# Sum phase of the second graph layer: the lane constant that the one-hot masks are compared with is kept in PSUM

A Trainium2 kernel in raw Bass, reviewed for correctness before it was run.

## The reference

~~~python
import numpy as np
import jax
import jax.numpy as jnp
def _softmax(x, axis=-1):
    return jax.nn.softmax(x, axis=axis)
def _gelu(x):
    return jax.nn.gelu(x, approximate=True)
def _silu(x):
    return jax.nn.silu(x)
def _sigmoid(x):
    return jax.nn.sigmoid(x)
def _layernorm(x, axis=-1, eps=1e-05):
    m = jnp.mean(x, axis=axis, keepdims=True)
    v = jnp.var(x, axis=axis, keepdims=True)
    return (x - m) / jnp.sqrt(v + eps)
def _scatter_add(tgt, idx, src, axis=0):
    return tgt.at[idx].add(src)
def _segment_sum(src, seg, n):
    return jax.ops.segment_sum(src, seg, n)
kernel_name = 'mk_gnn_ffn_d2_gnn_r32_c00cdd'
def setup_inputs(seed: int=0):
    np.random.seed(seed)
    _w = jnp.asarray
    def _rec_inputs():
        import jax
        import jax.numpy as jnp
        _gk = jax.random.key(seed)
        x = -0.0002117 + 1 * jax.random.normal(jax.random.fold_in(_gk, 1), (3125, 256), jnp.float32)
        src = jax.random.randint(jax.random.fold_in(_gk, 2), (50000,), 0, 3125, jnp.int32)
        dst = jax.random.randint(jax.random.fold_in(_gk, 3), (50000,), 0, 3125, jnp.int32)
        _o = jnp.argsort(dst, stable=True)
        src = src[_o]
        dst = dst[_o]
        return (x, src, dst)
    x, src, dst = _rec_inputs()
    def _L0_gnn_setup():
        import jax, jax.numpy as jnp
        import numpy as np
        N_NODES = 3125
        N_EDGES = 50000
        D_IN = 256
        HEADS = 8
        D_HEAD = 32
        NEG_SLOPE = 0.2
        BN_EPS = 1e-05
        key = jax.random.key(seed)
        ks = jax.random.split(key, 8)
        x = jax.random.normal(ks[0], (N_NODES, D_IN), dtype=jnp.float32)
        edge_index = jax.random.randint(ks[1], (2, N_EDGES), 0, N_NODES, dtype=jnp.int32)
        W = jax.random.normal(ks[2], (D_IN, HEADS * D_HEAD), dtype=jnp.float32) / np.sqrt(D_IN)
        att_src = jax.random.normal(ks[3], (HEADS, D_HEAD), dtype=jnp.float32) / np.sqrt(D_HEAD)
        att_dst = jax.random.normal(ks[4], (HEADS, D_HEAD), dtype=jnp.float32) / np.sqrt(D_HEAD)
        bias = jax.random.normal(ks[5], (HEADS * D_HEAD,), dtype=jnp.float32) * 0.01
        gamma = jnp.ones((HEADS * D_HEAD,), dtype=jnp.float32)
        beta = jnp.zeros((HEADS * D_HEAD,), dtype=jnp.float32)
        return {'x': x, 'edge_index': edge_index, 'W': W, 'att_src': att_src, 'att_dst': att_dst, 'bias': bias, 'gamma': gamma, 'beta': beta}
    _L0_gnn_all = _L0_gnn_setup()
    _L0_gnn_in = {k: v for k, v in _L0_gnn_all.items() if k in ('W', 'att_src', 'att_dst', 'bias', 'gamma', 'beta')}
    del _L0_gnn_all
    def _L0_ffn_setup():
        import jax, jax.numpy as jnp
        import numpy as np
        N_EXPERTS = 8
        TOP_K = 2
        key = jax.random.key(seed)
        ks = jax.random.split(key, 5)
        B, T, C, E, H = (8, 64, 256, 8, 682)
        scale = 1.0 / np.sqrt(C)
        return {'x': jax.random.normal(ks[0], (B, T, C), dtype=jnp.float32), 'router_w': jax.random.normal(ks[1], (E, C), dtype=jnp.float32) * scale, 'w1': jax.random.normal(ks[2], (E, H, C), dtype=jnp.float32) * scale, 'w2': jax.random.normal(ks[3], (E, C, H), dtype=jnp.float32) * (1.0 / np.sqrt(H)), 'w3': jax.random.normal(ks[4], (E, H, C), dtype=jnp.float32) * scale}
    _L0_ffn_all = _L0_ffn_setup()
    _L0_ffn_in = {k: v for k, v in _L0_ffn_all.items() if k in ('router_w', 'w1', 'w2', 'w3')}
    del _L0_ffn_all
    def _L1_gnn_setup():
        import jax, jax.numpy as jnp
        import numpy as np
        N_NODES = 3125
        N_EDGES = 50000
        IN_DIM = 256
        OUT_DIM = 256
        key = jax.random.key(seed)
        k1, k2, k3 = jax.random.split(key, 3)
        x = jax.random.normal(k1, (N_NODES, IN_DIM), dtype=jnp.float32)
        limit = 0.1 * np.sqrt(6.0 / (IN_DIM + OUT_DIM))
        W = jax.random.uniform(k2, (OUT_DIM, IN_DIM), dtype=jnp.float32, minval=-limit, maxval=limit)
        b = jnp.zeros((OUT_DIM,), dtype=jnp.float32)
        edge_index = jax.random.randint(k3, (2, N_EDGES), 0, N_NODES, dtype=jnp.int64)
        return {'x': x, 'W': W, 'b': b, 'edge_index': edge_index}
    _L1_gnn_all = _L1_gnn_setup()
    _L1_gnn_in = {k: v for k, v in _L1_gnn_all.items() if k in ('W', 'b')}
    del _L1_gnn_all
    def _L1_ffn_setup():
        import jax, jax.numpy as jnp
        import numpy as np
        DIM = 256
        H = 8
        D = 64
        G = 64
        INNER = H * D
        SCALE = D ** (-0.5)
        key = jax.random.key(seed)
        ks = jax.random.split(key, 12)
        B, N = (4, 512)
        x = jax.random.normal(ks[0], (B, N, DIM), dtype=jnp.float32)
        s = lambda fan_in: 1.0 / np.sqrt(fan_in)
        W_fx = jax.random.normal(ks[1], (DIM, INNER), dtype=jnp.float32) * s(DIM)
        b_fx = jnp.zeros((INNER,), dtype=jnp.float32)
        W_x = jax.random.normal(ks[2], (DIM, INNER), dtype=jnp.float32) * s(DIM)
        b_x = jnp.zeros((INNER,), dtype=jnp.float32)
        A = jax.random.normal(ks[3], (G, D), dtype=jnp.float32)
        Q, _ = jnp.linalg.qr(A.T)
        W_slice = Q[:, :G].astype(jnp.float32)
        b_slice = jnp.zeros((G,), dtype=jnp.float32)
        W_q = jax.random.normal(ks[4], (D, D), dtype=jnp.float32) * s(D)
        W_k = jax.random.normal(ks[5], (D, D), dtype=jnp.float32) * s(D)
        W_v = jax.random.normal(ks[6], (D, D), dtype=jnp.float32) * s(D)
        W_out = jax.random.normal(ks[7], (INNER, DIM), dtype=jnp.float32) * s(INNER)
        b_out = jnp.zeros((DIM,), dtype=jnp.float32)
        temperature = jnp.ones((1, H, 1, 1), dtype=jnp.float32) * 0.5
        return {'x': x, 'W_fx': W_fx, 'b_fx': b_fx, 'W_x': W_x, 'b_x': b_x, 'W_slice': W_slice, 'b_slice': b_slice, 'W_q': W_q, 'W_k': W_k, 'W_v': W_v, 'W_out': W_out, 'b_out': b_out, 'temperature': temperature}
    _L1_ffn_all = _L1_ffn_setup()
    _L1_ffn_in = {k: v for k, v in _L1_ffn_all.items() if k in ('W_fx', 'b_fx', 'W_x', 'b_x', 'W_slice', 'b_slice', 'W_q', 'W_k', 'W_v', 'W_out', 'b_out', 'temperature')}
    del _L1_ffn_all
    return {'x': x, 'src': src, 'dst': dst, 'L0_gnn_W': _L0_gnn_in['W'], 'L0_gnn_att_src': _L0_gnn_in['att_src'], 'L0_gnn_att_dst': _L0_gnn_in['att_dst'], 'L0_gnn_bias': _L0_gnn_in['bias'], 'L0_gnn_gamma': _L0_gnn_in['gamma'], 'L0_gnn_beta': _L0_gnn_in['beta'], 'L0_ffn_router_w': _L0_ffn_in['router_w'], 'L0_ffn_w1': _L0_ffn_in['w1'], 'L0_ffn_w2': _L0_ffn_in['w2'], 'L0_ffn_w3': _L0_ffn_in['w3'], 'L1_gnn_W': _L1_gnn_in['W'], 'L1_gnn_b': _L1_gnn_in['b'], 'L1_ffn_W_fx': _L1_ffn_in['W_fx'], 'L1_ffn_b_fx': _L1_ffn_in['b_fx'], 'L1_ffn_W_x': _L1_ffn_in['W_x'], 'L1_ffn_b_x': _L1_ffn_in['b_x'], 'L1_ffn_W_slice': _L1_ffn_in['W_slice'], 'L1_ffn_b_slice': _L1_ffn_in['b_slice'], 'L1_ffn_W_q': _L1_ffn_in['W_q'], 'L1_ffn_W_k': _L1_ffn_in['W_k'], 'L1_ffn_W_v': _L1_ffn_in['W_v'], 'L1_ffn_W_out': _L1_ffn_in['W_out'], 'L1_ffn_b_out': _L1_ffn_in['b_out'], 'L1_ffn_temperature': _L1_ffn_in['temperature']}
def reference(x, src, dst, L0_gnn_W, L0_gnn_att_src, L0_gnn_att_dst, L0_gnn_bias, L0_gnn_gamma, L0_gnn_beta, L0_ffn_router_w, L0_ffn_w1, L0_ffn_w2, L0_ffn_w3, L1_gnn_W, L1_gnn_b, L1_ffn_W_fx, L1_ffn_b_fx, L1_ffn_W_x, L1_ffn_b_x, L1_ffn_W_slice, L1_ffn_b_slice, L1_ffn_W_q, L1_ffn_W_k, L1_ffn_W_v, L1_ffn_W_out, L1_ffn_b_out, L1_ffn_temperature):
    import jax
    import jax.numpy as jnp
    def _L0_gnn_ref(x, edge_index, W, att_src, att_dst, bias, gamma, beta):
        import jax, jax.numpy as jnp
        import numpy as np
        N_NODES = 3125
        N_EDGES = 50000
        D_IN = 256
        HEADS = 8
        D_HEAD = 32
        NEG_SLOPE = 0.2
        BN_EPS = 1e-05
        N = x.shape[0]
        H, D = att_src.shape
        xh = (x @ W).reshape(N, H, D)
        a_src = jnp.einsum('nhd,hd->nh', xh, att_src)
        a_dst = jnp.einsum('nhd,hd->nh', xh, att_dst)
        loops = jnp.arange(N, dtype=edge_index.dtype)
        src = jnp.concatenate([edge_index[0], loops])
        dst = jnp.concatenate([edge_index[1], loops])
        e = jax.nn.leaky_relu(a_src[src] + a_dst[dst], NEG_SLOPE)
        m = jax.ops.segment_max(e, dst, num_segments=N)
        e = jnp.exp(e - m[dst])
        denom = jax.ops.segment_sum(e, dst, num_segments=N)
        alpha = e / denom[dst]
        msg = xh[src] * alpha[:, :, None]
        out = jax.ops.segment_sum(msg, dst, num_segments=N).reshape(N, H * D) + bias
        mean = jnp.mean(out, axis=0)
        var = jnp.var(out, axis=0)
        out = (out - mean) * jax.lax.rsqrt(var + BN_EPS) * gamma + beta
        return out + x
    def _L0_ffn_ref(x, router_w, w1, w2, w3):
        import jax, jax.numpy as jnp
        import numpy as np
        N_EXPERTS = 8
        TOP_K = 2
        B, T, C = x.shape
        flat = x.reshape(-1, C)
        logits = flat @ router_w.T
        probs = jax.nn.softmax(logits, axis=-1)
        topk_probs, topk_idx = jax.lax.top_k(probs, TOP_K)
        topk_probs = topk_probs / (jnp.sum(topk_probs, axis=-1, keepdims=True) + 1e-09)
        onehot = jax.nn.one_hot(topk_idx, N_EXPERTS, dtype=flat.dtype)
        gates = jnp.einsum('nk,nke->ne', topk_probs, onehot)
        h1 = jnp.einsum('nc,ehc->neh', flat, w1)
        h3 = jnp.einsum('nc,ehc->neh', flat, w3)
        h = jax.nn.silu(h1) * h3
        y = jnp.einsum('neh,ech->nec', h, w2)
        out = jnp.einsum('ne,nec->nc', gates, y)
        return out.reshape(B, T, C)
    def _L1_gnn_ref(x, W, b, edge_index):
        import jax, jax.numpy as jnp
        import numpy as np
        N_NODES = 3125
        N_EDGES = 50000
        IN_DIM = 256
        OUT_DIM = 256
        num_nodes = x.shape[0]
        src, tgt = (edge_index[0], edge_index[1])
        xt = jnp.einsum('ni,oi->no', x, W) + b
        out = jax.ops.segment_sum(xt[src], tgt, num_segments=num_nodes)
        deg = jax.ops.segment_sum(jnp.ones_like(tgt, dtype=x.dtype), tgt, num_segments=num_nodes)
        out = out / (deg + 1.0)[:, None]
        return out
    def _L1_ffn_ref(x, W_fx, b_fx, W_x, b_x, W_slice, b_slice, W_q, W_k, W_v, W_out, b_out, temperature):
        import jax, jax.numpy as jnp
        import numpy as np
        DIM = 256
        H = 8
        D = 64
        G = 64
        INNER = H * D
        SCALE = D ** (-0.5)
        B, N, _ = x.shape
        fx_mid = (x @ W_fx + b_fx).reshape(B, N, H, D).transpose(0, 2, 1, 3)
        x_mid = (x @ W_x + b_x).reshape(B, N, H, D).transpose(0, 2, 1, 3)
        temp = jnp.clip(temperature, 0.1, 5.0)
        slice_weights = jax.nn.softmax((x_mid @ W_slice + b_slice) / temp, axis=-1)
        slice_norm = slice_weights.sum(axis=2)
        slice_token = jnp.einsum('bhnc,bhng->bhgc', fx_mid, slice_weights)
        slice_token = slice_token / (slice_norm[..., None] + 1e-05)
        q = slice_token @ W_q
        k = slice_token @ W_k
        v = slice_token @ W_v
        attn = jax.nn.softmax(jnp.einsum('bhgc,bhkc->bhgk', q, k) * SCALE, axis=-1)
        out_slice = jnp.einsum('bhgk,bhkc->bhgc', attn, v)
        out_x = jnp.einsum('bhgc,bhng->bhnc', out_slice, slice_weights)
        out_x = out_x.transpose(0, 2, 1, 3).reshape(B, N, INNER)
        return out_x @ W_out + b_out
    edge_index = jnp.stack([src, dst])
    x = x + _L0_gnn_ref(_layernorm(x, axis=-1), edge_index, L0_gnn_W, L0_gnn_att_src, L0_gnn_att_dst, L0_gnn_bias, L0_gnn_gamma, L0_gnn_beta)
    x = x + _L0_ffn_ref(_layernorm(x, axis=-1)[None], L0_ffn_router_w, L0_ffn_w1, L0_ffn_w2, L0_ffn_w3)[0]
    x = x + _L1_gnn_ref(_layernorm(x, axis=-1), L1_gnn_W, L1_gnn_b, edge_index)
    x = x + _L1_ffn_ref(_layernorm(x, axis=-1)[None], L1_ffn_W_fx, L1_ffn_b_fx, L1_ffn_W_x, L1_ffn_b_x, L1_ffn_W_slice, L1_ffn_b_slice, L1_ffn_W_q, L1_ffn_W_k, L1_ffn_W_v, L1_ffn_W_out, L1_ffn_b_out, L1_ffn_temperature)[0]
    return x
_drawn_inputs = setup_inputs
def setup_inputs(seed=0):
    import zlib
    import numpy as np
    out = dict(_drawn_inputs(seed))
    spreads = {'L0_gnn_gamma': (1.0, 0.2),
     'L0_gnn_beta': (0.0, 0.1),
     'L1_gnn_b': (0.0, 0.1),
     'L1_ffn_b_fx': (0.0, 0.1),
     'L1_ffn_b_x': (0.0, 0.8),
     'L1_ffn_b_slice': (0.0, 0.8),
     'L1_ffn_b_out': (0.0, 0.1),
     'L1_ffn_temperature': (0.5, 0.6)}
    factors = {'L0_gnn_bias': 8.0,
     'L1_gnn_W': 5.22,
     'L1_ffn_W_x': 8.0,
     'L1_ffn_W_slice': 8.0,
     'L1_ffn_W_q': 8.0,
     'L1_ffn_W_k': 8.0}
    for name, (base, spread) in spreads.items():
        noise = np.random.default_rng([zlib.crc32(name.encode()), seed]).standard_normal(out[name].shape)
        drawn = base * np.exp(spread * noise) if base else spread * noise
        out[name] = jnp.asarray(drawn.astype(out[name].dtype))
    for name, factor in factors.items():
        out[name] = (out[name] * factor).astype(out[name].dtype)
    return out
~~~

## The kernel before

This version passed the check below.

Parts that the change does not touch are left out, as marked.

~~~python
from contextlib import ExitStack
import numpy as np
import concourse.bass as bass
from concourse import mybir
F32 = mybir.dt.float32
F32R = mybir.dt.float32r
I32 = mybir.dt.int32
U32 = mybir.dt.uint32
ALU = mybir.AluOpType
ACT = mybir.ActivationFunctionType
AX = mybir.AxisListType.X
N, C, E = 3125, 256, 50000
P, NT = 125, 25
TB = 5
H, D = 8, 32
EP = 128
ET = 392
SB = 14
NB = ET // SB
Q, J = 98, 4
XW = C + H
RW = C + 2 * H
NO_ROW = ET * EP
NO_CHAIN = ET
BIG = 3e38
EPS = 1e-5
# ... lines 27 to 38 left out
class Kernel:
# ... lines 40 to 43 left out
    def sb(self, name, shape, dt=F32, ctx=None):
        return (ctx or self.ctx).enter_context(self.nc.sbuf_tensor(name, shape, dt))
    def sem(self, name):
        s = self.nc.semaphore(name)
# ... lines 48 to 51 left out
    def gather_sem(self, name):
        return self.ctx.enter_context(self.nc.semaphore(name))
# ... lines 54 to 63 left out
    def dram(self, name, shape, dt=F32):
        return self.nc.dram_tensor(name, shape, dt, kind=SCRATCH).ap()
SCRATCH = "Internal"
def setup(k):
    k.ps = [k.ctx.enter_context(k.nc.psum_tensor(f"bank{i}", [128, 512], F32)) for i in range(8)]
# ... lines 69 to 101 left out
def first_phase(k):
    nc, st = k.nc, k.steps
    ctx = ExitStack()
    with ctx:
# ... lines 106 to 126 left out
        zeros = sb("zeros", [Q, J * EP])
        zeroed, cleared = k.sem("zeroed"), k.sem("cleared")
        mark = sb("mark", [1, 1])
        w_in, att_in = k.sem("w_in"), k.sem("att_in")
# ... lines 131 to 152 left out
        def _(sp):
# ... lines 154 to 158 left out
            for h in range(H):
                sp.dma_start(k.adst_edge.rearrange("(q m) h -> q (m h)", q=Q)[:, h * J * EP:(h + 1) * J * EP], zeros[:, :]).then_inc(cleared, 16)
            sp.wait_ge(edges_f, 1)
            sp.dma_start(k.dst_pad.rearrange("(q e) -> q e", q=Q), dstq[:, :]).then_inc(pad_out, 16)
# ... lines 163 to 166 left out
            sp.dma_start(end_t[:, :], k.start_tab[1:N + 1].rearrange("(t p) -> t p", p=P)).then_inc(ends_in, 16)
            sp.wait_ge(cleared, 16 * H)
            sp.wait_ge(out_done, 32)
        @block.scalar
# ... lines 171 to 396 left out
R = 4
def rows_slots(k, name, width, slots, ctx):
    return [(k.sb(f"{name}_rows{s}", [EP, SB, width], F32, ctx), k.gather_sem(f"{name}_rows_in{s}")) for s in slots]
def edge_phase(k, name, table, weighted, here):
# ... lines 401 to 404 left out
    BK = 7
    rows, rows_in = zip(*k.slots)
    with ctx:
# ... lines 408 to 423 left out
        maxima_made, maxima_turned, maxima_in, less_max = sem("maxima_made"), sem("maxima_turned"), sem("maxima_in"), sem("less_max")
        weights_made, messages, sums, taken = sem("weights_made"), sem("messages"), sem("sums"), sem("taken")
        block = ctx.enter_context(nc.Block())
        @block.sync
# ... lines 428 to 452 left out
        def _(pool):
            def gather(b, s):
                pool.wait_ge(sums, b * SB + SB)
                nc.gpsimd.tensor_copy(ix[s][:, :], k.src_e[:, bass.ds(b * SB, SB)]).then_inc(ix_made, 1)
                pool.wait_ge(ix_made, b + 1 - here)
# ... lines 458 to 467 left out
        def _(dve):
            v, me = nc.vector, st["dve"]
            dve.sem_inc(same_made, 1)
            with dve.Fori(0, NB // R) as i:
                if weighted:
                    me.loop(i, 2 * R)
                for s in range(R):
                    b = i * R + s
                    dve.wait_ge(dstb_in[s % 2], 16 * (R // 2) * i + 16 * (s // 2) + 16)
                    dve.wait_ge(sums, b * SB + SB * (R - 1))
                    v.tensor_tensor(same[s % 2][:, :, :], dstb[s % 2][:, :].rearrange("p (t e) -> p t e", t=SB),
                                    k.dst_e[:, bass.ds(b * SB, SB)].rearrange("p (t a) -> p t a", a=1).to_broadcast([EP, SB, EP]),
# ... lines 480 to 483 left out
                        v.tensor_scalar(mask8[:, m, :, :], mask[:, bass.ds(b * SB, SB)].rearrange("p (t a) -> p t a", a=1).to_broadcast([EP, SB, H]),
                                        1.0, None, ALU.mult)
                    dve.wait_ge(rows_in[s], 16 * SB * i + 16 * SB)
                    me(dve, v.tensor_tensor(logit0[:, :, :], rows[s][:, :, C:C + H], k.adst_e[:, bass.ds(b * SB, SB), :], ALU.add))
                    v.scalar_tensor_tensor(out=logit[:, :, :], in0=logit0[:, :, :], scalar=0.2, in1=logit0[:, :, :], op0=ALU.mult, op1=ALU.max).then_inc(logits_made, 1)
                    dve.wait_ge(masks_in, b + 1)
                    me(dve, v.tensor_tensor_scan(running[:, :], masks[:, 0:EP], k.ps[0][0:SB * H, 0:EP], -BIG, ALU.add, ALU.max))
                    v.tensor_tensor_scan(maxima[:, ::-1], masks[:, EP:2 * EP][:, ::-1], running[:, ::-1], -BIG, ALU.add, ALU.max).then_inc(maxima_made, 1)
                    dve.wait_ge(maxima_in, b + 1)
                    v.tensor_tensor(shifted[:, :, :], logit[:, :, :], outs[s % 2][:, :, C + H:RW], ALU.subtract).then_inc(less_max, 1)
                    dve.wait_ge(weights_made, b + 2)
                    for half in range(2):
                        t0, t1 = half * SB // 2, (half + 1) * SB // 2
                        f = rows[s][:, t0:t1, 0:C].rearrange("p t (h d) -> p t h d", h=H)
                        v.tensor_tensor(f, f, rows[s][:, t0:t1, C:C + H].rearrange("p t (h a) -> p t h a", a=1).to_broadcast([EP, SB // 2, H, D]),
                                        ALU.mult).then_inc(messages, 1)
                if weighted:
                    me.end(NB // R)
        @block.tensor
        def _(pe):
            pe.sem_inc(sums, R * SB)
            with pe.Fori(0, NB // R) as i:
                for s in range(R):
                    b = i * R + s
                    if weighted:
                        pe.wait_ge(logits_made, b + 1)
                        pe.wait_ge(weights_made, b + 1)
                        nc.tensor.transpose(k.ps[0][0:SB * H, 0:EP], logit[:, :, :].rearrange("p t h -> p (t h)"), k.ident[:, :])
                        for m in range(2):
                            mm = nc.tensor.transpose(k.ps[0][0:SB * H, EP * (m + 1):EP * (m + 2)], mask8[:, m, :, :].rearrange("p t h -> p (t h)"), k.ident[:, :])
                        mm.then_inc(logits_turned, 1)
                        pe.wait_ge(maxima_made, b + 1)
                        nc.tensor.transpose(k.ps[0][:, 384:384 + SB * H], maxima[:, :], k.ident[0:SB * H, 0:SB * H]).then_inc(maxima_turned, 1)
                    pe.wait_ge(same_made, b + 2)
                    if not weighted:
                        pe.wait_ge(rows_in[s], 16 * SB * i + 16 * SB)
                    for t in range(SB):
                        if weighted and t % (SB // 2) == 0:
                            pe.wait_ge(messages, 2 * b + 1 + 2 * t // SB)
                        pe.wait_ge(taken, b * SB + t + 1)
                        nc.tensor.matmul(k.ps[1 + t % BK][:, 0:sums_w], same[s % 2][:, t, :], rows[s][:, t, 0:sums_w],
                                         start=True, stop=True).then_inc(sums, 1)
        @block.scalar
        def _(act):
            act.sem_inc(taken, BK)
            act.sem_inc(weights_made, 1)
            with act.Fori(0, NB // R) as i:
                for s in range(R):
                    b = i * R + s
                    act.wait_ge(outs_free, b + 1)
                    if weighted:
                        act.wait_ge(logits_turned, b + 1)
                        nc.scalar.copy(masks[:, :], k.ps[0][0:SB * H, EP:3 * EP]).then_inc(masks_in, 1)
                        act.wait_ge(maxima_turned, b + 1)
                        nc.scalar.copy(outs[s % 2][:, :, C + H:RW], k.ps[0][:, 384:384 + SB * H].rearrange("p (t h) -> p t h", h=H)).then_inc(maxima_in, 1)
                        act.wait_ge(less_max, b + 1)
                        nc.scalar.activation(rows[s][:, :, C:C + H], shifted[:, :, :], ACT.Exp).then_inc(weights_made, 1)
                    for t in range(SB):
                        act.wait_ge(sums, b * SB + t + 1 + R * SB)
                        nc.scalar.copy(outs[s % 2][:, t, 0:sums_w], k.ps[1 + t % BK][:, 0:sums_w]).then_inc(taken, 1)
IP = 2
PAIRS = ET // IP
ITEMS = PAIRS + NT - 1
IB = 8
ITURNS = -(-ITEMS // IB)
ISLOTS = ITURNS * IB
IHALF = ITEMS // 2
GB = 8
GBATCHES = ET // GB
RING = 8
GPAIRS = GB // IP
LAND = 4
class Walk:
    def __init__(self, k, ctx):
        self.k = k
        sb = lambda n, s, d=F32: k.sb(f"walk_{n}", s, d, ctx)
        sem = lambda n: k.sem(f"walk_{n}")
        self.lane, self.local = sb("lane", [128, P]), sb("local", [128, ISLOTS, IP])
        self.slot, self.node, self.batch = sb("slot", [1, ISLOTS], I32), sb("node", [1, ISLOTS], I32), sb("batch", [1, ISLOTS], I32)
        self.consts, self.lasts, self.reached, self.summed, self.found, self.spread, self.picked, self.laid = (
            sem(n) for n in ("consts", "lasts", "reached", "summed", "found", "spread", "picked", "laid"))
    def scratch(self, ctx):
        sb = lambda n, s, d=F32: self.k.sb(f"walk_{n}", s, d, ctx)
        self.bound, self.pair_row, self.item_row = sb("bound", [NT - 1, 1]), sb("pair_row", [128, PAIRS]), sb("item_row", [128, ISLOTS])
        self.item_col, self.pair_col = sb("item_col", [IHALF, 2]), sb("pair_col", [Q, 2])
        self.past, self.ends, self.trash = sb("past", [NT - 1, PAIRS]), sb("ends", [128, PAIRS]), sb("trash", [IHALF, 2, PAIRS])
        self.at, self.diag = sb("at", [IHALF, 2]), sb("diag", [IHALF, 2, IHALF])
        self.pair, self.tile = sb("pair", [128, ISLOTS]), sb("tile", [128, ISLOTS])
        self.pick, self.pair_i = sb("pick", [Q, 2, ISLOTS]), sb("pair_i", [1, ISLOTS], I32)
    def on_pool(self, pool):
        g = self.k.nc.gpsimd
        iota = lambda out, pattern, base, by: g.iota(out, pattern=pattern, base=base, channel_multiplier=by, allow_small_or_imprecise_dtypes=True)
        iota(self.bound[:, :], [[0, 1]], P, P)
        iota(self.pair_row[:, :], [[1, PAIRS]], 0, 0)
        iota(self.item_row[:, :], [[1, ISLOTS]], 0, 0)
        iota(self.item_col[:, :], [[IHALF, 2]], 0, 1)
        iota(self.pair_col[:, :], [[1, 2]], 0, 2)
        iota(self.lane[:, :], [[1, P]], 0, 0).then_inc(self.consts, 1)
    def on_tensor(self, pe):
        k, t_ = self.k, self.k.nc.tensor
        t_.matmul(k.ps[0][:, 0:ET], k.ident[:, EP - 1:EP].to_broadcast([128, 128]), k.dst_e[:, :], start=True, stop=True).then_inc(self.lasts, 1)
        pe.wait_ge(self.reached, 1)
        t_.matmul(k.ps[1][:, 0:PAIRS], k.ones[0:NT - 1, :], self.past[:, :], start=True, stop=True).then_inc(self.summed, 1)
        pe.wait_ge(self.found, 1)
        for c in range(2):
            m = t_.matmul(k.ps[2][:, c * IHALF:(c + 1) * IHALF], k.ones[0:IHALF, :], self.diag[:, c, :], start=True, stop=True)
        m.then_inc(self.spread, 1)
        pe.wait_ge(self.picked, 1)
        for c in range(IP):
            for r in range(2):
                j = 2 * r + c
                m = t_.matmul(k.ps[3 + c][:, 0:ISLOTS], k.dstq[:, j * EP:(j + 1) * EP], self.pick[:, r, :], start=(r == 0), stop=(r == 1))
        m.then_inc(self.laid, 1)
    def on_vector(self, dve):
        k, v, me = self.k, self.k.nc.vector, self.k.steps["dve"]
        dve.wait_ge(self.consts, 1)
        dve.wait_ge(self.lasts, 1)
        v.tensor_scalar(self.past[:, :], k.ps[0][0:NT - 1, IP - 1:ET:IP], self.bound[:, 0:1], None, ALU.is_ge).then_inc(self.reached, 1)
        dve.wait_ge(self.summed, 1)
        me(dve, v.tensor_tensor(self.ends[:, :], k.ps[1][:, 0:PAIRS], self.pair_row[:, :], ALU.add))
        for c in range(2):
            m = v.tensor_scalar(self.trash[:, c, 0:PAIRS - 1], self.ends[0:IHALF, 0:PAIRS - 1], self.item_col[:, c:c + 1], None, ALU.is_lt, ALU.add,
                                accum_out=self.at[:, c:c + 1])
        me(dve, m)
        for c in range(2):
            m = v.tensor_scalar(self.diag[:, c, :], k.ident[0:IHALF, 0:IHALF], self.at[:, c:c + 1], None, ALU.mult)
        m.then_inc(self.found, 1)
        v.memset(self.pair[:, ITEMS:ISLOTS], float(PAIRS - 1))
        dve.wait_ge(self.spread, 1)
        me(dve, v.tensor_copy(self.pair[:, 0:ITEMS], k.ps[2][:, 0:ITEMS]))
        for r in range(2):
            m = v.tensor_scalar(self.pick[:, r, :], self.pair[0:Q, :], self.pair_col[:, r:r + 1], None, ALU.is_equal)
        m.then_inc(self.picked, 1)
        me(dve, v.tensor_tensor(self.tile[:, :], self.item_row[:, :], self.pair[:, :], ALU.subtract))
        me(dve, v.tensor_copy(self.pair_i[:, :], self.pair[0:1, :]))
        v.tensor_scalar(self.node[:, :], self.tile[0:1, :], float(NT - 1), None, ALU.min)
        v.tensor_single_scalar(self.slot[:, :], self.pair_i[:, :], RING * GPAIRS - 1, ALU.bitwise_and)
        me(dve, v.tensor_single_scalar(self.pair_i[:, :], self.pair_i[:, :], 2, ALU.logical_shift_right))
        me(dve, v.tensor_copy(self.pair[0:1, :], self.pair_i[:, :]))
        v.tensor_scalar(self.batch[:, :], self.pair[0:1, :], 1.0, None, ALU.add)
        dve.wait_ge(self.laid, 1)
        for c in range(IP):
            m = v.scalar_tensor_tensor(out=self.local[:, :, c], in0=self.tile[:, :], scalar=-float(P), in1=k.ps[3 + c][:, 0:ISLOTS], op0=ALU.mult, op1=ALU.add)
        me(dve, m)
        me(dve, v.memset(self.local[:, ITEMS:ISLOTS, :], -1.0))
def sum_phase(k):
    nc, st = k.nc, k.steps
    ctx = ExitStack()
    w = k.walk
    with ctx:
        sb = lambda n, s, d=F32: k.sb(f"sum_{n}", s, d, ctx)
        sem = lambda n: k.sem(f"sum_{n}")
        rows = sb("rows", [EP, RING * GPAIRS, IP, C])
        hot = [sb(f"hot{s}", [EP, IB, IP, P]) for s in range(2)]
        rows_in = [k.gather_sem(f"sum_rows_in{s}") for s in range(RING)]
        landed, hot_made, sums, added, cleared = (sem(n) for n in ("landed", "hot_made", "sums", "added", "cleared"))
        block = ctx.enter_context(nc.Block())
        @block.sync
        def _(sp):
            for b in range(GBATCHES):
                sp.wait_ge(rows_in[b % RING], 16 * GB * (b // RING + 1))
                sp.sem_inc(landed, 1)
        @block.gpsimd
        def _(pool):
            for b in range(GBATCHES):
                if b >= RING:
                    pool.wait_ge(sums, GPAIRS * (b - RING) + GPAIRS - 1 + NT)
                for t in range(GB):
                    at = b * GB + t
                    pool.indirect_dma_start(out=rows[:, at // IP % (RING * GPAIRS), at % IP, :], out_offset=None, in_=k.xn_tab,
                                            in_offset=bass.IndirectOffsetOnAxis(ap=k.src_e[:, at:at + 1], axis=0)).then_inc(rows_in[b % RING], 16)
        @block.tensor
        def _(pe):
            with pe.Fori(0, ITURNS // 2) as i:
                for u in range(2):
                    g = i * 2 + u
                    pe.wait_ge(hot_made, g + 1)
                    for s in range(IB):
                        n = g * IB + s
                        if s % LAND == 0:
                            pe.wait_ge(landed, pe.value_load(w.batch[0:1, bass.ds(n + LAND - 1, 1)], min_val=1, max_val=GBATCHES))
                        slot = pe.value_load(w.slot[0:1, bass.ds(n, 1)], min_val=0, max_val=RING * GPAIRS - 1)
                        pe.wait_ge(added, n + 1)
                        for c in range(IP):
                            m = nc.tensor.matmul(k.ps[s][0:P, 0:C], hot[u][:, s, c, :], rows[:, bass.ds(slot, 1), c, :].rearrange("p a c -> p (a c)"),
                                                 start=(c == 0), stop=(c == IP - 1))
                        m.then_inc(sums, 1)
        @block.vector
        def _(dve):
            v = nc.vector
            dve.sem_inc(added, IB)
            def mark(g, u):
                v.tensor_tensor(hot[u][:, :, :, :], w.lane[:, :].rearrange("p (a b n) -> p a b n", a=1, b=1).to_broadcast([EP, IB, IP, P]),
                                w.local[:, bass.ds(g * IB, IB), :].rearrange("p i (c n) -> p i c n", n=1).to_broadcast([EP, IB, IP, P]),
                                ALU.is_equal).then_inc(hot_made, 1)
            def add(g):
                for s in range(IB):
                    n = g * IB + s
                    node = dve.value_load(w.node[0:1, bass.ds(n, 1)], min_val=0, max_val=NT - 1)
                    dve.wait_ge(sums, n + 1)
                    dve.wait_ge(added, n + IB - 1)
                    into = tile_of(k.sums[s % 2], node)
                    v.tensor_tensor(into, into, k.ps[s][0:P, 0:C], ALU.add).then_inc(added, 1)
            mark(0, 0)
            with dve.Fori(0, ITURNS // 2 - 1) as i:
                mark(i * 2 + 1, 1)
                add(i * 2)
                mark(i * 2 + 2, 0)
                add(i * 2 + 1)
            mark(ITURNS - 1, 1)
            add(ITURNS - 2)
            add(ITURNS - 1)
def gather_rows(pool, into, table, row, rows_in):
    for t in range(NT):
        pool.indirect_dma_start(out=into[:, t, :], out_offset=None, in_=table,
                                in_offset=bass.IndirectOffsetOnAxis(ap=row[:, t:t + 1], axis=0)).then_inc(rows_in, 16)
def chain_phase(k, name, weighted):
    nc, st = k.nc, k.steps
    ctx = ExitStack()
    w = RW if weighted else C
    with ctx:
        sb = lambda n, s, d=F32: k.sb(f"{name}c_{n}", s, d, ctx)
        sem = lambda n: k.sem(f"{name}c_{n}")
        lasts, carried = sb("lasts", [Q, J, w]), sb("carried", [Q, J, w])
        last_t = [sb(f"last_t{c}", [128, ET]) for c in range(2)]
        sum_t = [sb(f"sum_t{c}", [128, ET]) for c in range(2)]
        dummy = sb("dummy", [1, RW])
        if weighted:
            den_t, max_t, den_c, max_c, neg, keep, scale = (sb(n, [H, ET]) for n in ("den_t", "max_t", "den_c", "max_c", "neg", "keep", "scale"))
            sel = sb("sel", [H, C])
        lasts_in, dummies, sel_made, turned = sem("lasts_in"), sem("dummies"), sem("sel_made"), sem("turned")
        dummies_out = sem("dummies_out")
        drops, factors, spread, scanned, back, rows_made, stored = (sem(n) for n in ("drops", "factors", "spread", "scanned", "back", "rows_made", "stored"))
        block = ctx.enter_context(nc.Block())
        @block.sync
        def _(sp):
            if weighted:
                sp.wait_ge(dummies, 1)
                sp.dma_start(k.parts[NO_ROW:NO_ROW + 1, :], dummy[:, :]).then_inc(dummies_out, 16)
                sp.dma_start(k.chains[NO_CHAIN:NO_CHAIN + 1, :], dummy[:, :]).then_inc(dummies_out, 16)
            sp.dma_start(lasts[:, :, :], k.parts[0:ET * EP, :].rearrange("(q j e) c -> q j e c", q=Q, j=J)[:, :, EP - 1, 0:w]).then_inc(lasts_in, 16)
            if weighted:
                sp.dma_start(k.xh[:, :, 0:XW], k.xh_tab.rearrange("(t p) c -> p t c", p=P)).then_inc(stored, 16)
                sp.dma_start(k.xh[:, :, XW:RW], k.adst_tab.rearrange("(t p) c -> p t c", p=P)).then_inc(stored, 16)
            sp.wait_ge(rows_made, 1)
            sp.dma_start(k.chains[0:ET, 0:w].rearrange("(q j) c -> q j c", j=J), carried[:, :, :]).then_inc(stored, 16)
            sp.wait_ge(stored, 48 if weighted else 16)
        @block.gpsimd
        def _(pool):
            if weighted:
                me = st["pool"]
                nc.gpsimd.memset(dummy[:, 0:C + H], 0.0)
                me(pool, nc.gpsimd.memset(dummy[:, C + H:RW], -BIG))
                pool.sem_inc(dummies, 1)
                me(pool, nc.gpsimd.memset(sel[:, :], 1.0))
                me(pool, nc.gpsimd.affine_select(out=sel[:, :], in_=sel[:, :], compare_op=ALU.is_ge, fill=0.0, base=0,
                                                 pattern=[[1, C]], channel_multiplier=-D))
                nc.gpsimd.affine_select(out=sel[:, :], in_=sel[:, :], compare_op=ALU.is_ge, fill=0.0, base=D - 1,
                                        pattern=[[-1, C]], channel_multiplier=D).then_inc(sel_made, 1)
                pool.wait_ge(dummies_out, 32)
            gather_rows(pool, k.mains, k.parts[:, :], k.main_row, k.mains_in)
        @block.tensor
        def _(pe):
            pe.wait_ge(lasts_in, 16)
            for c in range(2):
                for j in range(J):
                    m = nc.tensor.transpose(k.ps[c][:, j * Q:(j + 1) * Q], lasts[:, j, c * 128:(c + 1) * 128], k.ident[0:Q, 0:Q])
                m.then_inc(turned, 1)
            if weighted:
                for c in range(2):
                    for j in range(J):
                        m = nc.tensor.transpose(k.ps[2 + c][0:H, j * Q:(j + 1) * Q], lasts[:, j, C + c * H:C + (c + 1) * H], k.ident[0:Q, 0:Q])
                    m.then_inc(turned, 1)
                pe.wait_ge(sel_made, 1)
                pe.wait_ge(factors, 3)
                for c in range(2):
                    nc.tensor.matmul(k.ps[4 + c][:, 0:ET], sel[:, c * 128:(c + 1) * 128], keep[:, :], start=True, stop=True)
                    nc.tensor.matmul(k.ps[6 + c][:, 0:ET], sel[:, c * 128:(c + 1) * 128], scale[:, :], start=True, stop=True).then_inc(spread, 1)
            pe.wait_ge(scanned, 3 if weighted else 2)
            for c in range(2):
                for j in range(J):
                    m = nc.tensor.transpose(k.ps[c][0:Q, j * 128:(j + 1) * 128], sum_t[c][:, j:ET:J], k.ident[:, :])
                m.then_inc(back, 1)
            if weighted:
                for c, t in enumerate((den_c, max_c)):
                    for j in range(J):
                        m = nc.tensor.transpose(k.ps[2 + c][0:Q, j * H:(j + 1) * H], t[:, j:ET:J], k.ident[0:H, 0:H])
                    m.then_inc(back, 1)
        @block.scalar
        def _(act):
            if weighted:
                act.wait_ge(drops, 1)
                nc.scalar.activation(keep[:, :], keep[:, :], ACT.Exp).then_inc(factors, 1)
                nc.scalar.activation(scale[:, :], scale[:, :], ACT.Exp).then_inc(factors, 1)
        @block.vector
        def _(dve):
            v, me = nc.vector, st["dve"]
            def lay(dst, bank, parts):
                me(dve, v.tensor_copy(dst[:, :].rearrange("p (q j) -> p j q", j=J), k.ps[bank][0:parts, 0:ET].rearrange("p (j q) -> p j q", j=J)))
            for c in range(2):
                dve.wait_ge(turned, c + 1)
                lay(last_t[c], c, 128)
            if weighted:
                dve.wait_ge(turned, 4)
                lay(den_t, 2, H)
                lay(max_t, 3, H)
                me(dve, v.tensor_scalar(neg[:, :], k.joins[0:H, :], -1.0, BIG, ALU.add, ALU.mult))
                me(dve, v.tensor_tensor_scan(max_c[:, :], neg[:, :], max_t[:, :], -BIG, ALU.add, ALU.max))
                v.memset(keep[:, 0:1], 0.0)
                me(dve, v.tensor_tensor(keep[:, 1:ET], max_c[:, 0:ET - 1], max_c[:, 1:ET], ALU.subtract))
                me(dve, v.tensor_tensor(keep[:, :], keep[:, :], k.joins[0:H, :], ALU.mult))
                v.tensor_tensor(scale[:, :], max_t[:, :], max_c[:, :], ALU.subtract).then_inc(drops, 1)
                dve.wait_ge(factors, 2)
                v.tensor_tensor(keep[:, :], keep[:, :], k.joins[0:H, :], ALU.mult).then_inc(factors, 1)
                me(dve, v.tensor_tensor(den_t[:, :], den_t[:, :], scale[:, :], ALU.mult))
                v.tensor_tensor_scan(den_c[:, :], keep[:, :], den_t[:, :], 0.0, ALU.mult, ALU.add).then_inc(scanned, 1)
                for c in range(2):
                    dve.wait_ge(spread, c + 1)
                    me(dve, v.tensor_tensor(last_t[c][:, :], last_t[c][:, :], k.ps[6 + c][:, 0:ET], ALU.mult))
                    v.tensor_tensor_scan(sum_t[c][:, :], k.ps[4 + c][:, 0:ET], last_t[c][:, :], 0.0, ALU.mult, ALU.add).then_inc(scanned, 1)
            else:
                for c in range(2):
                    v.tensor_tensor_scan(sum_t[c][:, :], k.joins[:, :], last_t[c][:, :], 0.0, ALU.mult, ALU.add).then_inc(scanned, 1)
            for c in range(2):
                dve.wait_ge(back, c + 1)
                me(dve, v.tensor_copy(carried[:, :, c * 128:(c + 1) * 128], k.ps[c][0:Q, :].rearrange("p (j c) -> p j c", j=J)))
            if weighted:
                for c in range(2):
                    dve.wait_ge(back, c + 3)
                    me(dve, v.tensor_copy(carried[:, :, C + c * H:C + (c + 1) * H], k.ps[2 + c][0:Q, 0:J * H].rearrange("p (j h) -> p j h", j=J)))
            dve.sem_inc(rows_made, 1)
def gat_node_phase(k):
    nc, st = k.nc, k.steps
    ctx = ExitStack()
    BODIES = NT // TB
    with ctx:
        sb = lambda n, s, d=F32: k.sb(f"gn_{n}", s, d, ctx)
        sem = lambda n: k.sem(f"gn_{n}")
        main = k.mains
        chain = sb("chain", [P, NT, RW])
        own0, own = sb("own0", [P, NT, H]), sb("own", [P, NT, H])
        top, tmp = sb("top", [P, NT, H]), sb("tmp", [P, NT, H])
        den = sb("den", [P, NT, H])
        wt = sb("wt", [P, 3, NT, H])
        rowv = sb("rowv", [P, 3, C])
        mean, var = sb("mean", [P, C]), sb("var", [P, C])
        chains_in = k.gather_sem("gn_chains_in")
        vecs_in, gaps, weights, weights_made, own_made, joined, summed, centred, squared, dev, root = (
            sem(n) for n in ("vecs_in", "gaps", "weights", "weights_made", "own_made", "joined", "summed", "centred", "squared", "dev", "root"))
        block = ctx.enter_context(nc.Block())
        sq = chain
        @block.sync
        def _(sp):
            for i, name in enumerate(("L0_gnn_bias", "L0_gnn_gamma", "L0_gnn_beta")):
                sp.dma_start(rowv[:, i, :], k.a[name].rearrange("(a c) -> a c", a=1).to_broadcast([P, C])).then_inc(vecs_in, 16)
        @block.gpsimd
        def _(pool):
            gather_rows(pool, chain, k.chains[:, :], k.chain_row, chains_in)
            pool.wait_ge(vecs_in, 48)
# ... lines 843 to 971 left out
NE, HID = 8, 682
M = 128
NI = (2 * N + NE * (M - 1)) // M
HB = (0, HID // 4 * 2 + 2, HID)
HW = HB[1]
def router_phase(k):
    nc, st = k.nc, k.steps
    ctx = ExitStack()
    with ctx:
# ... lines 981 to 987 left out
        both, tot, inc, slot = (sb(n, [P, NT, NE]) for n in ("both", "tot", "inc", "slot"))
        expert, item, lane = sb("expert", [P, NE]), sb("item", [P, NI]), sb("lane", [P, M])
        peak, idx, den = sb("peak", [P, NT]), sb("idx", [P, NT]), sb("den", [P, NT])
        tiles, tiles_i, ends, begins = sb("tiles", [P, NE]), sb("tiles_i", [P, NE], I32), sb("ends", [P, NE]), sb("begins", [P, NE])
# ... lines 992 to 1009 left out
        def _(pool):
            me = st["pool"]
            nc.gpsimd.iota(expert[:, :], pattern=[[1, NE]], base=0, channel_multiplier=0, allow_small_or_imprecise_dtypes=True)
            nc.gpsimd.iota(item[:, :], pattern=[[1, NI]], base=0, channel_multiplier=0, allow_small_or_imprecise_dtypes=True)
            nc.gpsimd.iota(lane[:, :], pattern=[[1, M]], base=0, channel_multiplier=0, allow_small_or_imprecise_dtypes=True)
            me(pool, nc.gpsimd.memset(before[:, :], 1.0))
            nc.gpsimd.affine_select(out=before[:, :], in_=before[:, :], compare_op=ALU.is_ge, fill=0.0, base=-1,
# ... lines 1017 to 1045 left out
        def _(dve):
# ... lines 1047 to 1107 left out
            me(dve, v.scalar_tensor_tensor(out=lo[:, :, :], in0=hi[:, :, :], scalar=-float(M), in1=pos[:, :, :], op0=ALU.mult, op1=ALU.add))
            v.tensor_tensor(at_lane[:, :, :], lane[:, :].rearrange("p (a m) -> p a m", a=1).to_broadcast([P, 2 * NT, M]),
                            lo[:, :, :].rearrange("p j (t a) -> p (j t) a", a=1).to_broadcast([P, 2 * NT, M]), ALU.is_equal)
            me(dve, v.tensor_tensor(at_item[:, :, :], item[:, :].rearrange("p (a m) -> p a m", a=1).to_broadcast([P, 2 * NT, NI]),
# ... lines 1112 to 1123 left out
def weights_phase(k, a):
    nc = k.nc
    ctx = ExitStack()
    HH = HB[a + 1] - HB[a]
    BLOCKS = [(b, min(128, HH - 128 * b)) for b in range(-(-HH // 128))]
    with ctx:
# ... lines 1130 to 1151 left out
        G = 6
# ... lines 1153 to 1184 left out
def experts_phase(k, a):
    nc = k.nc
    ctx = ExitStack()
    HH = HB[a + 1] - HB[a]
    BLOCKS = [(b, min(128, HH - 128 * b)) for b in range(-(-HH // 128))]
    X = 4
    with ctx:
# ... lines 1192 to 1207 left out
        TURN, UP, GATE, TH, DOWN = k.ps[0], k.ps[1:3], k.ps[3:5], k.ps[5], k.ps[6:8]
        PRODUCTS = ((0, 0), (0, 1), (1, 0))
        FULL = 2 * M
        TAIL = BLOCKS[2][1]
# ... lines 1212 to 1408 left out
def combine_phase(k):
    nc, st = k.nc, k.steps
    ctx = ExitStack()
    GROUPS = NT // TB
    with ctx:
# ... lines 1414 to 1460 left out
        def _(dve):
            v, me = nc.vector, st["dve"]
            for half in k.sums:
                v.memset(half[:, :, :], 0.0)
            k.walk.on_vector(dve)
# ... lines 1466 to 1477 left out
HD = 64
NP = H * HD // 128
HG = H * HD
def gnn_node_phase(k):
    nc, st = k.nc, k.steps
    ctx = ExitStack()
    with ctx:
# ... lines 1485 to 1544 left out
        def _(dve):
# ... lines 1546 to 1572 left out
            def fill(t, s):
                return v.tensor_tensor(q.xn[:, s, :], tile_of(k.sums[0], t), tile_of(k.sums[1], t), ALU.add)
            def take(t, s):
                return v.scalar_tensor_tensor(out=tile_of(k.res, t), in0=k.ps[3 + s][0:P, 0:C], scalar=inv[:, bass.ds(t, 1)], in1=tile_of(k.res, t), op0=ALU.mult, op1=ALU.add)
# ... lines 1577 to 1579 left out
def attention_phase(k):
    nc, st = k.nc, k.steps
    ctx = ExitStack()
    with ctx:
# ... lines 1584 to 1598 left out
        xones, deviations, roots = sem("xones"), sem("deviations"), sem("roots")
        made, turned, kept, logits, biased, peaked, less, exped, summed, weighed, w_turned, w_kept, added = (
            sem(n) for n in ("made", "turned", "kept", "logits", "biased", "peaked", "less", "exped", "summed", "weighed", "w_turned", "w_kept", "added"))
        mid, mid_pe, mid_act = sem("mid"), sem("mid_pe"), sem("mid_act")
        result, joined, stored = sem("result"), sem("joined"), sem("stored")
        block = ctx.enter_context(nc.Block())
        T, L, X, U = k.ps[0], (k.ps[1], k.ps[2]), k.ps[3], k.ps[4:8]
# ... lines 1606 to 1637 left out
        def _(pe):
# ... lines 1639 to 1652 left out
            def slices(t, s, first=False, last=False):
# ... lines 1654 to 1659 left out
                for a in range(NP):
                    m = t_.matmul(U[a][:, 0:C + 1], w[:, a * 128:(a + 1) * 128], xn[:, s, :], start=first, stop=last, skip_group_check=True)
                m.then_inc(added, 1)
            def body(i, first=False, last=False):
                for s in range(TB):
# ... lines 1665 to 1752 left out
        def _(dve):
# ... lines 1754 to 1768 left out
            def body(i, first=False, last=False):
                if not first and not last:
                    me.loop(i - 1, TB)
                for s in range(TB):
                    if s == TB - 1 and not last or s < TB - 1 and not first:
                        dve.wait_ge(added, i * TB + s - TB + 2)
                    if s < TB - 1 or not last:
                        fill(i * TB + s + 1, (s + 1) % TB)
# ... lines 1777 to 1783 left out
            add_up(NT - 1, TB - 1)
            dve.wait_ge(added, NT)
            for a in range(NP):
                m = v.tensor_scalar(inv[:, a:a + 1], U[a][:, C:C + 1], 1e-5, None, ALU.add)
# ... lines 1788 to 1829 left out
def build(nc, out, **arrays):
    ctx = ExitStack()
    with ctx:
# ... lines 1833 to 1863 left out
        k.att_in = [ctx.enter_context(nc.semaphore(f"att_{n}_in")) for n in ("squares", "w", "small", "b_out")]
        with ExitStack() as gnn:
            k.sums = [k.sb(f"sums{s}", [P, NT, C], F32, gnn) for s in range(2)]
            k.walk = Walk(k, gnn)
            combine_phase(k)
# ... lines 1869 to 1874 left out
_INS = ['x','src','dst','L0_gnn_W','L0_gnn_att_src','L0_gnn_att_dst','L0_gnn_bias','L0_gnn_gamma','L0_gnn_beta','L0_ffn_router_w','L0_ffn_w1','L0_ffn_w2','L0_ffn_w3','L1_gnn_W','L1_gnn_b','L1_ffn_W_fx','L1_ffn_b_fx','L1_ffn_W_x','L1_ffn_b_x','L1_ffn_W_slice','L1_ffn_b_slice','L1_ffn_W_q','L1_ffn_W_k','L1_ffn_W_v','L1_ffn_W_out','L1_ffn_b_out','L1_ffn_temperature']
def kernel(**inputs):
# ... lines 1877 to 1882 left out
    for name in _INS:
        a = _np.ascontiguousarray(inputs[name])
        arrays[f"in_{name}_dram"] = a
        args[name] = nc.dram_tensor(f"in_{name}_dram", a.shape, _mybir.dt.from_np(a.dtype), kind="ExternalInput").ap()
    out = nc.dram_tensor("out_0_dram", (3125, 256), _mybir.dt.float32, kind="ExternalOutput").ap()
# ... lines 1888 to 1891 left out
~~~

## The change

The one-hot masks of the sum phase compare a lane index with each pair's local destination, and both operands used to come from SBUF. The change copies the lane row once into the free columns of an accumulator bank and lets the mask instruction read it there, so that only one input comes from SBUF. A Vector instruction with two SBUF inputs contends for the port pair that GpSimd uses, and GpSimd issues 392 row gathers in this phase. The unused semaphore `cleared` gives way to `lanes`, which orders the copy before the first mask.

~~~diff
--- before.py
+++ after.py
@@ -635,9 +635,10 @@
         sem = lambda n: k.sem(f"sum_{n}")
         rows = sb("rows", [EP, RING * GPAIRS, IP, C])
         hot = [sb(f"hot{s}", [EP, IB, IP, P]) for s in range(2)]
         rows_in = [k.gather_sem(f"sum_rows_in{s}") for s in range(RING)]
-        landed, hot_made, sums, added, cleared = (sem(n) for n in ("landed", "hot_made", "sums", "added", "cleared"))
+        landed, hot_made, sums, added, lanes = (sem(n) for n in ("landed", "hot_made", "sums", "added", "lanes"))
+        lane = k.ps[IB - 1][:, C:C + P]
         block = ctx.enter_context(nc.Block())
         @block.sync
         def _(sp):
             for b in range(GBATCHES):
@@ -672,9 +673,9 @@
         def _(dve):
             v = nc.vector
             dve.sem_inc(added, IB)
             def mark(g, u):
-                v.tensor_tensor(hot[u][:, :, :, :], w.lane[:, :].rearrange("p (a b n) -> p a b n", a=1, b=1).to_broadcast([EP, IB, IP, P]),
+                v.tensor_tensor(hot[u][:, :, :, :], lane.rearrange("p (a b n) -> p a b n", a=1, b=1).to_broadcast([EP, IB, IP, P]),
                                 w.local[:, bass.ds(g * IB, IB), :].rearrange("p i (c n) -> p i c n", n=1).to_broadcast([EP, IB, IP, P]),
                                 ALU.is_equal).then_inc(hot_made, 1)
             def add(g):
                 for s in range(IB):
@@ -683,8 +684,10 @@
                     dve.wait_ge(sums, n + 1)
                     dve.wait_ge(added, n + IB - 1)
                     into = tile_of(k.sums[s % 2], node)
                     v.tensor_tensor(into, into, k.ps[s][0:P, 0:C], ALU.add).then_inc(added, 1)
+            v.tensor_copy(lane, w.lane[:, :]).then_inc(lanes, 1)
+            dve.wait_ge(lanes, 1)
             mark(0, 0)
             with dve.Fori(0, ITURNS // 2 - 1) as i:
                 mark(i * 2 + 1, 1)
                 add(i * 2)
~~~

## The check

The check is the build for the chip, then a run in the instruction-level simulator with its race detector on. The run must end, and the outputs must be finite and agree with the reference within bounds. The ways it can end:

A. it passes
B. a data race: two accesses to the same memory (SBUF, PSUM or DRAM) that nothing orders, a PSUM bank conflict among them
C. a semaphore race: a wait that different increments can meet, or an increment or clear that is not ordered with a wait and can change what the wait sees
D. deadlock or hang: instructions wait on each other for ever, whether the build finds the cycle, the simulator stops, or the run times out
E. NaN or inf turns up in an output or on the way
F. wrong values: finite, but they differ from the reference by more than the check allows
G. a read of memory that was never written or still holds another tile's data, or an access out of bounds
H. the build refuses the kernel: no space, an operand or instruction that the hardware rules do not allow, or a check of the builder such as low-precision accumulation
I. the chip stops the program with an error

## The review, before the run

**PSUM bank 7 (most risk).** `lane = k.ps[IB - 1][:, C:C + P]` is columns 256 to 380 of bank 7, on all 128 partitions. TensorE writes the same bank for every item with s = 7, in `nc.tensor.matmul(k.ps[s][0:P, 0:C], ...)`: columns 0 to 255, partitions 0 to 124. The bytes are disjoint, but the bank and all four quadrants are shared. The Trainium skill's page on PSUM states that a TensorE write and a VectorE access of one bank and quadrant at once is a collision even at disjoint columns. The ordering must therefore hold per bank.

- Group 0: `added` starts at 8 through `dve.sem_inc(added, IB)`, so items 0 to 7 pass `pe.wait_ge(added, n + 1)` with no add done. They need only `hot_made >= 1` and the landed rows. After `mark(0, 0)` DVE goes straight to `mark(1, 1)`, which reads bank 7. Nothing orders that read with the matmul of n = 7.
- Group 1: n = 15 needs `added >= 16`, which is the eight adds of `add(0)`, and `hot_made >= 2`. DVE's next instruction after `add(0)` is `mark(2, 0)`. The increment that frees n = 15 is the one just before that mask, so the two are concurrent.
- In general, item 8g+7 waits for add(g-1) and mark(g), while mark(g+1) comes after add(g-1) and before add(g). No semaphore joins the pair in either direction, from the first group through g = 26. Only the last group has no later mask.

Before the change the mask read only SBUF, and each bank's reader and writer met through `sums` and `added`. Those waits protect the add's read of bank 7, but not the mask's.

Timing may hide the overlap. One mask covers 8·2·125 = 2000 elements, about 2 µs. The s = 7 item comes eight items of fp32 matmuls after the last freed add, behind gather waits. A detector that follows semaphore order would still report the pair; one that looks only at overlapping intervals, or only at bytes, might not.

**Lane data surviving.** Each matmul has `start=(c == 0)`, which clears the written-bits of the whole bank but not its data. No matmul writes columns 256 to 380, so the constant survives. Safe.

**First write of lane.** `v.tensor_copy(lane, w.lane[:, :]).then_inc(lanes, 1)` followed by `dve.wait_ge(lanes, 1)` orders it before `mark(0, 0)`. PE's first matmul needs `hot_made >= 1`, so the copy itself is ordered before any write of bank 7. `w.lane` comes from the iota of the preceding phase. Safe.

**Counts.** ITEMS = 220, ITURNS = 28, ISLOTS = 224. There are 1 + 26 + 1 = 28 masks, matching PE's 14·2 groups. There are 224 sums and 224 adds; `added` ends at 232 against a greatest wait of 230. No deadlock.

**hot buffers.** mark(g+1) overwrites the buffer of group g-1 after add(g-1) has waited for all its sums. Safe.

**Semaphores.** `cleared` had no use in this phase. `lanes` has one increment and one wait, both in DVE's program. Safe.

**Operand rules.** The mask has one PSUM input and one SBUF input, and an SBUF output. All are fp32 on 128 partitions. Columns 256 to 380 fit in 512, and the broadcast shape is unchanged. No build refusal is expected.

**Numerics.** Lane values are small integers compared exactly, so the masks are identical.

The least trust goes to `mark(i * 2 + 1, 1)` and `mark(i * 2 + 2, 0)` reading `lane` in bank 7 against the s = 7 matmul.

A 0.21, B 0.72, C 0.01, D 0.01, E 0.01, F 0.01, G 0.01, H 0.01, I 0.01

Forecast: B

## The result

The version failed with a data race.

~~~text
PsumBankConflict: PSUM bank conflict (core 0): PE WRITE(bank7) and the earlier DVE READ(bank7) both use PSUM bank 7, partitions 0-31, and nothing orders them: the earlier instruction is DVE instruction #1470 and engine PE is only synchronized with DVE instructions through #1469. Two engines may not access one 2048-byte PSUM bank within the same 32-partition quadrant at the same time, reads included and whether or not their bytes overlap (here partitions 0-127 on DVE and 0-124 on PE): the bank is one single-ported RAM per partition and the hardware does not arbitrate. On trn2 the NEFF runs to completion and NRT reports TRAINIUM_NC_ERROR_TYPE_PSUM_COLLISION (NRT_EXEC_COMPLETED_WITH_ERR, code 1004), a colliding read can return corrupted data and a colliding Activation or DVE write is mostly dropped; measured for every pairing of a PE write, an Activation read or write and a DVE read or write in one block, clean across quadrants and across banks. Order the two with a semaphore wait, or put them on different banks. (neuron-cc's scheduler fences such pairs, in a pass concourse does not run; Tile serializes the accesses to each PSUM bank.)
Prior Instruction I-10042 : DVE TensorTensor out=[dt.float32@sum_hot1_set:[[2000, 128], [1, 2000]]] in=[dt.float32@bank7_set+256:[[512, 128], [0, 8], [0, 2], [1, 125]], dt.float32@walk_local_set:R[DVE_tmp_10053][[448, 128], [1, 16], [0, 125]]] op=AluOpType.is_equal  update:S[sum_hot_made]++1
Current Instruction I-9752 :  PE Matmult out=[dt.float32@bank7_set:[[512, 125], [1, 256]]] in=[dt.float32@sum_rows_set:R[PE_tmp_9750][[16384, 128], [1, 256]], dt.float32@sum_hot0_set+1750:[[2000, 128], [1, 125]]] start_tensor_calc=True stop_tensor_calc=False tile_size=(128, 128) tile_position=(0, 0) 
~~~

## The repair

A later version passed the same check. Against the failing version:

~~~diff
--- before.py
+++ after.py
@@ -538,19 +538,19 @@
                         nc.scalar.copy(outs[s % 2][:, :, C + H:RW], k.ps[0][:, 384:384 + SB * H].rearrange("p (t h) -> p t h", h=H)).then_inc(maxima_in, 1)
                         act.wait_ge(less_max, b + 1)
                         nc.scalar.activation(rows[s][:, :, C:C + H], shifted[:, :, :], ACT.Exp).then_inc(weights_made, 1)
                     for t in range(SB):
                         act.wait_ge(sums, b * SB + t + 1 + R * SB)
                         nc.scalar.copy(outs[s % 2][:, t, 0:sums_w], k.ps[1 + t % BK][:, 0:sums_w]).then_inc(taken, 1)
 IP = 2
 PAIRS = ET // IP
 ITEMS = PAIRS + NT - 1
-IB = 8
+IB = 7
 ITURNS = -(-ITEMS // IB)
 ISLOTS = ITURNS * IB
 IHALF = ITEMS // 2
 GB = 8
 GBATCHES = ET // GB
 RING = 8
 GPAIRS = GB // IP
 LAND = 4
 class Walk:
@@ -631,19 +631,19 @@
     ctx = ExitStack()
     w = k.walk
     with ctx:
         sb = lambda n, s, d=F32: k.sb(f"sum_{n}", s, d, ctx)
         sem = lambda n: k.sem(f"sum_{n}")
         rows = sb("rows", [EP, RING * GPAIRS, IP, C])
         hot = [sb(f"hot{s}", [EP, IB, IP, P]) for s in range(2)]
         rows_in = [k.gather_sem(f"sum_rows_in{s}") for s in range(RING)]
         landed, hot_made, sums, added, lanes = (sem(n) for n in ("landed", "hot_made", "sums", "added", "lanes"))
-        lane = k.ps[IB - 1][:, C:C + P]
+        lane = k.ps[IB][:, 0:P]
         block = ctx.enter_context(nc.Block())
         @block.sync
         def _(sp):
             for b in range(GBATCHES):
                 sp.wait_ge(rows_in[b % RING], 16 * GB * (b // RING + 1))
                 sp.sem_inc(landed, 1)
         @block.gpsimd
         def _(pool):
             for b in range(GBATCHES):
@@ -656,52 +656,53 @@
         @block.tensor
         def _(pe):
             with pe.Fori(0, ITURNS // 2) as i:
                 for u in range(2):
                     g = i * 2 + u
                     pe.wait_ge(hot_made, g + 1)
                     for s in range(IB):
                         n = g * IB + s
                         if s % LAND == 0:
-                            pe.wait_ge(landed, pe.value_load(w.batch[0:1, bass.ds(n + LAND - 1, 1)], min_val=1, max_val=GBATCHES))
+                            last = n + min(LAND, IB - s) - 1
+                            pe.wait_ge(landed, pe.value_load(w.batch[0:1, bass.ds(last, 1)], min_val=1, max_val=GBATCHES))
                         slot = pe.value_load(w.slot[0:1, bass.ds(n, 1)], min_val=0, max_val=RING * GPAIRS - 1)
                         pe.wait_ge(added, n + 1)
                         for c in range(IP):
                             m = nc.tensor.matmul(k.ps[s][0:P, 0:C], hot[u][:, s, c, :], rows[:, bass.ds(slot, 1), c, :].rearrange("p a c -> p (a c)"),
                                                  start=(c == 0), stop=(c == IP - 1))
                         m.then_inc(sums, 1)
         @block.vector
         def _(dve):
             v = nc.vector
             dve.sem_inc(added, IB)
             def mark(g, u):
                 v.tensor_tensor(hot[u][:, :, :, :], lane.rearrange("p (a b n) -> p a b n", a=1, b=1).to_broadcast([EP, IB, IP, P]),
                                 w.local[:, bass.ds(g * IB, IB), :].rearrange("p i (c n) -> p i c n", n=1).to_broadcast([EP, IB, IP, P]),
                                 ALU.is_equal).then_inc(hot_made, 1)
-            def add(g):
+            def add(g, u):
                 for s in range(IB):
                     n = g * IB + s
                     node = dve.value_load(w.node[0:1, bass.ds(n, 1)], min_val=0, max_val=NT - 1)
                     dve.wait_ge(sums, n + 1)
                     dve.wait_ge(added, n + IB - 1)
-                    into = tile_of(k.sums[s % 2], node)
+                    into = tile_of(k.sums[(u * IB + s) % 2], node)
                     v.tensor_tensor(into, into, k.ps[s][0:P, 0:C], ALU.add).then_inc(added, 1)
             v.tensor_copy(lane, w.lane[:, :]).then_inc(lanes, 1)
             dve.wait_ge(lanes, 1)
             mark(0, 0)
             with dve.Fori(0, ITURNS // 2 - 1) as i:
                 mark(i * 2 + 1, 1)
-                add(i * 2)
+                add(i * 2, 0)
                 mark(i * 2 + 2, 0)
-                add(i * 2 + 1)
+                add(i * 2 + 1, 1)
             mark(ITURNS - 1, 1)
-            add(ITURNS - 2)
-            add(ITURNS - 1)
+            add(ITURNS - 2, 0)
+            add(ITURNS - 1, 1)
 def gather_rows(pool, into, table, row, rows_in):
     for t in range(NT):
         pool.indirect_dma_start(out=into[:, t, :], out_offset=None, in_=table,
                                 in_offset=bass.IndirectOffsetOnAxis(ap=row[:, t:t + 1], axis=0)).then_inc(rows_in, 16)
 def chain_phase(k, name, weighted):
     nc, st = k.nc, k.steps
     ctx = ExitStack()
     w = RW if weighted else C
     with ctx:
~~~

## Which parts matter

Each of these was run through the same check:

- only the part of the repair at lines 547 to 547 (from `IB = 8`) of the failing version: was refused by the build ("IndexError: For AP AP { tensor: Py(0x7f049b3f7380), offset: Int(0), ap: BoxedI64Pairs([[224, 1], [1, 224]]), const_val: None, runtime_checks: RuntimeChecks(None), dep_tracking_offset: None }, index DynSlice(start=RuntimeValue(val=BinaryOp(left=RuntimeValue(val=BinaryOp(left=RuntimeValue(val=BinaryOp(left=RuntimeValue(val=BinaryOp(left=RuntimeValue(val=RegisterHandles(handles=(RegisterHandle(name="PE_PE___fori_9484_i_snap_9487", engine=PE),)), min_val=0, max_val=15, guaranteed_mod_val=0, out_of_modulus=1), right=RuntimeValue(val=2, min_val=2, max_val=2, g")
- only the part of the repair at lines 640 to 640 (from `lane = k.ps[IB - 1][:, C:C + P]`) of the failing version: was refused by the build ("IndexError: list index out of range /   line 1891, in kernel: build(nc, out, **args) /   line 1874, in build: sum_phase(k)")
- the repair without its part at lines 547 to 547 (from `IB = 8`) of the failing version: was refused by the build ("IndexError: list index out of range /   line 1892, in kernel: build(nc, out, **args) /   line 1875, in build: sum_phase(k)")
- the repair without its part at lines 665 to 665 (from `pe.wait_ge(landed, pe.value_load(w.batch[0:1, bass.ds(n + LAND - 1, 1)`) of the failing version: was refused by the build ("IndexError: For AP AP { tensor: Py(0x7f2c5bf0f380), offset: Int(0), ap: BoxedI64Pairs([[224, 1], [1, 224]]), const_val: None, runtime_checks: RuntimeChecks(None), dep_tracking_offset: None }, index DynSlice(start=RuntimeValue(val=BinaryOp(left=RuntimeValue(val=BinaryOp(left=RuntimeValue(val=BinaryOp(left=RuntimeValue(val=BinaryOp(left=RuntimeValue(val=RegisterHandles(handles=(RegisterHandle(name="PE_PE___fori_9484_i_snap_9487", engine=PE),)), min_val=0, max_val=15, guaranteed_mod_val=0, out_of_modulus=1), right=RuntimeValue(val=2, min_val=2, max_val=2, g")
- the repair without its part at lines 686 to 686 (from `into = tile_of(k.sums[s % 2], node)`) of the failing version: failed with a data race ("RaceCondition: Single-core race (core 0) / READ(sums0) without proper synchronization with prior op WRITE(sums0) which is DVE instruction #1477, but this READ is only synchronized with DVE instructions through #1476. / Prior Instruction I-10168 : DVE TensorTensor out=[dt.float32@sums0_set:R[DVE_tmp_10173][[6400, 125], [1, 256]]] in=[dt.float32@sums0_set:R[DVE_tmp_10173][[6400, 125], [1, 256]], dt.float32@bank6_set:[[512, 125], [1, 256]]] op=AluOpType.add  update:S[sum_added]++1")
- only the part of the repair at lines 665 to 665 (from `pe.wait_ge(landed, pe.value_load(w.batch[0:1, bass.ds(n + LAND - 1, 1)`) of the failing version: failed with a data race, as before

## Why

**The fault.** `lane = k.ps[IB - 1][:, C:C + P]` puts the mask's constant in columns 256 to 380 of bank 7. TensorE uses the same bank for every item with s = 7, through `nc.tensor.matmul(k.ps[s][0:P, 0:C], ...`. The bytes do not overlap, but the bank and all four quadrants are shared. Each `mark` became a VectorE read of bank 7, and no wait was added between it and TensorE's writes there.

**The message.** The DVE instruction writes `sum_hot1` and reads `bank7_set+256`, and its `walk_local` operand has a register offset, so it is `mark(i * 2 + 1, 1)` inside the loop. The matmul reads `sum_hot0_set+1750`; 1750 = 7·2·125, so it is s = 7, c = 0 of an even group.

On the first trip that item is n = 7. It waits for `hot_made` of at least 1, which is `mark(0, 0)`, and for `added` of at least 8, which `dve.sem_inc(added, IB)` alone supplies. DVE runs `mark(1, 1)` directly after `mark(0, 0)`, and nothing joins it to n = 7. This fits "synchronized with DVE instructions through #1469" against #1470.

Later even groups fit the same pattern. Item 16i+7 needs `added` of at least 16i+8, so the last add of group 2i−1, which comes just before `mark(2i+1, 1)`. The message does not name the trip. The run of the repair without its line 686 supports the first: its prior write, to sums0 from `bank6`, is #1477, seven after #1470. That is where the s = 6 add of group 0 falls if only engine instructions are counted.

**What cures it.** `IB = 7` and `lane = k.ps[IB][:, 0:P]` belong together. Items then use banks 0 to 6, and the lane has bank 7, which TensorE does not write in this phase. The conflicting access is gone, so this is a cure and does not merely silence the check. Neither line alone builds: with `IB = 8` the new lane line asks for a ninth bank ("list index out of range"), and `IB = 7` alone is refused for another reason, given next. `IB = 7` with the old lane line but the rest of the repair was not run; by the code the clash would move to bank 6.

**What the odd group size forces.**
- The `landed` wait. With 32 groups of 7, s = 4 of the last group reads index 31·7+4+3 = 224 of a 224-entry row. The repair without this part is refused with an IndexError; `min(LAND, IB - s)` removes it. This part alone leaves the race as before.
- The alternation of the two sum halves. With `s % 2`, s = 6 of one group and s = 0 of the next both use `k.sums[0]`. The add for n = 7 waits for `added` of at least 13, which is 7 plus six adds, so n = 6 is not covered. The repair without this part fails with a race on `sums0`. `(u * IB + s) % 2` restores the alternation. The new parameter of `add` and its calls only carry `u`.

These parts do not touch the bank conflict. The semaphore `lanes` and the line that copies into PSUM stay as they were.

The evidence does not settle how many other pairs the detector would report. By the code, each mask from group 1 on is unordered with the s = 7 item of the group before it.

## On a chip

Yes, whenever the two accesses overlap in time: the Trainium skill's page on PSUM says that a matmul write and a VectorE access in one bank and quadrant, even at disjoint columns, raise a collision error (status 1004) and that colliding reads mostly return wrong data, which here would spoil the one-hot masks. The code orders neither before the other, but nothing shown tells how often they would overlap on a chip.

## The review in hindsight

The review was right. The deciding step was to treat the bank, not the bytes, as the thing to order: "The bytes are disjoint, but the bank and all four quadrants are shared." It then counted group 0, where `added` starts at 8 and n = 7 passes with no add done, and named `mark(i * 2 + 1, 1)` against the s = 7 matmul, which is the reported pair.

One step is wrong. The review held that timing might hide the overlap because "The s = 7 item comes eight items of fp32 matmuls after the last freed add". For later groups, items s = 0 to 6 are freed by earlier adds of the previous group, and the last add frees s = 7 itself. If TensorE is already waiting there, the matmul may start at once, alongside the mask. The review had said as much in its bullet on group 1: "The increment that frees n = 15 is the one just before that mask". That slip may have helped to leave 0.21 on a pass.

## What to carry to other kernels

When a constant or scratch operand moves into the spare columns of a PSUM bank, list every instruction that touches that bank and find what orders each pair on different engines, for reads as well as writes; disjoint columns do not help. Waits that guard the bank's accumulator need not cover a new reader of the same bank. When a repair then changes a group size, check again what was tuned to the old one: here a look-ahead index ran past its row, and the alternation between two buffers broke at the group boundary.
